# A change to a kernel

A Trainium2 kernel in raw Bass. Each change is traced through the code before it is run; then its result is given, and at the end why.

## The inputs

From the reference program:

~~~python
kernel_name = 'mk_gnn_resnorm_d4_gnn_r16_a76f2f'
~~~

The reference program's inputs, by name, type and shape:

~~~text
x: float32 [6250, 256]
src: int32 [100000]
dst: int32 [100000]
edge_attr_128: float32 [100000, 128]
edge_weight: float32 [100000]
L0_gnn_W: float32 [256, 256]
L0_gnn_b: float32 [256]
L1_gnn_W1: float32 [256, 256]
L1_gnn_b1: float32 [256]
L1_gnn_W2: float32 [256, 256]
L1_gnn_b2: float32 [256]
L1_gnn_eps: float32 []
L1_gnn_gamma: float32 [256]
L1_gnn_beta: float32 [256]
L2_gnn_eps: float32 [1]
L2_gnn_W1: float32 [256, 256]
L2_gnn_b1: float32 [256]
L2_gnn_g1: float32 [256]
L2_gnn_be1: float32 [256]
L2_gnn_W2: float32 [256, 256]
L2_gnn_b2: float32 [256]
L2_gnn_g2: float32 [256]
L2_gnn_be2: float32 [256]
L3_gnn_w_W: float32 [256, 256]
L3_gnn_w_b: float32 [256]
L3_gnn_ew_W: float32 [128, 256]
L3_gnn_ew_b: float32 [256]
L3_gnn_a_W: float32 [768, 1]
L3_gnn_a_b: float32 [1]
~~~

## The kernel

This version passes the check below. Parts that the changes do not touch are left out, as marked.

~~~python
from contextlib import ExitStack
import concourse.bass as bass
from concourse import mybir
P = 128
ALU = mybir.AluOpType
ACT = mybir.ActivationFunctionType
F32 = mybir.dt.float32
I32 = mybir.dt.int32
BF16 = mybir.dt.bfloat16
U8 = mybir.dt.uint8
AX_X = mybir.AxisListType.X
N_NODES = 6250
# ... lines 13 to 24 left out
G = 8
RG = 4
R = G * RG
BIN = 16
FULL = BIN * P
SLOTS = T * BIN
SUMS = SLOTS + T
GROUPS = SLOTS // G
ROUNDS = (T - 1) // 2
PADS = T * FULL - N_EDGES
MOST_SLOTS = (N_EDGES + T * (P - 1)) // P
ITERS = -(-MOST_SLOTS // R)
# ... lines 37 to 47 left out
RING_USES = [-(-GROUPS // RG), -(-GROUPS // RG), GROUPS // RG, GROUPS // RG, 0]
assert PADS >= 0 and CH <= P and CH % BIN == 0 and GROUPS % RG == 2 and 2 * G == BIN and R == 2 * BIN
# ... lines 50 to 66 left out
NJ = -(-T // 2)
# ... lines 68 to 73 left out
def wait(eng, sem, n):
    if not isinstance(n, int) or n > 0:
        eng.wait_ge(sem, n)
# ... lines 77 to 111 left out
def quarters(r):
    return range(2, RG) if isinstance(r, int) and r < 0 else range(RG)
def group_of(r, k):
    return r * RG + (k + 2)
def bin_of(r, k):
    return r * 2 + (1 + k // 2)
def sums_until(layer, r, k):
    return r * (2 * BIN + 2) + (layer * SUMS + (BIN + 1) * (1 + k // 2) + (k % 2) * (G + 1))
# ... lines 120 to 126 left out
def ring_group_3(b, u, k):
    return b, u * RG + k
# ... lines 129 to 131 left out
def gnn_program(nc, a, out):
    with ExitStack() as ctx:
# ... lines 134 to 143 left out
        tile_src = sb("tile_src", [P, SUMS + 1], I32)
        tile_dst = sb("tile_dst", [P, SUMS + 1], I32)
# ... lines 146 to 156 left out
        ident = sb("ident", [P, P])
        iota = sb("iota", [P, P])
        ones = sb("ones", [P, P])
        before = sb("before", [P, P])
# ... lines 161 to 248 left out
        bin_tile = [tile[:, 0:SUMS].rearrange("p (b i) -> p b i", i=BIN + 1) for tile in (tile_src, tile_dst)]
        table_at = [flat_dst[:, 400:400 + SUMS], z1[:, 128:128 + SUMS]]
# ... lines 251 to 258 left out
        ps = ctx.enter_context(nc.psum_tensor("ps", [P, 8, 512], F32))
# ... lines 260 to 263 left out
        def y_pair(j, i):
            bank = 6 if isinstance(j, int) and j >= NJ - 2 else 5
            return ps[:, bank, i * D:(i + 1) * D]
# ... lines 267 to 277 left out
        names = """units_known pads_set list_ready list_in list_psum listed cross_ready lanes_ready chain_psum
# ... lines 279 to 285 left out
          idx_token sel_ready summed added eps_ready
# ... lines 287 to 290 left out
        sem = {n: ctx.enter_context(nc.semaphore(n)) for n in names.split()}
# ... lines 292 to 310 left out
        def ring_filled(layer, r, k):
            n = (2 + k) % RG
            return gathered[n], r * (16 * G) + 16 * G * (layer * RING_USES[n] + 1 + (2 + k) // RG)
        def ring_slots_3(e):
            return slice(e % RG3 * G, (e % RG3 + 1) * G)
        def ring_filled_3(b, e):
            n = e % RG3
            return gathered[n], b * (RG * 16 * G) + 16 * G * (3 * RING_USES[n] + e // RG3 + 1)
# ... lines 319 to 347 left out
        def _(sp):
# ... lines 349 to 356 left out
            sp.dma_start(bc[:, 0, :], a["L0_gnn_b"].rearrange("(a d) -> a d", a=1).to_broadcast([P, D])).then_inc(sem["weights_in"], 16)
            sp.dma_start(ewW[:, :], a["L3_gnn_ew_W"]).then_inc(sem["weights_in"], 16)
            aw = a["L3_gnn_a_W"].rearrange("n o -> (n o)")
            sp.dma_start(bc[:, 1, :], aw[2 * D:3 * D].rearrange("(a d) -> a d", a=1).to_broadcast([P, D])).then_inc(sem["weights_in"], 16)
            sp.dma_start(bc[:, 2, :], a["L3_gnn_ew_b"].rearrange("(a d) -> a d", a=1).to_broadcast([P, D])).then_inc(sem["weights_in"], 16)
# ... lines 362 to 365 left out
            with nc.allow_non_contiguous_dma(reason="a few hundred words, once"):
# ... lines 367 to 370 left out
                for c, v in ((EPS1, a["L1_gnn_eps"]), (EPS2, a["L2_gnn_eps"]), (AB, a["L3_gnn_a_b"])):
                    sp.dma_start(col[:, c:c + 1], v.rearrange("(a d) -> a d", a=1).to_broadcast([P, 1])).then_inc(sem["cols_in"], 16)
# ... lines 373 to 394 left out
            def load_weights(w1, w2, vectors):
# ... lines 396 to 398 left out
                for j, v in enumerate(vectors):
                    sp.dma_start(bc[:, j, :], v.rearrange("(a d) -> a d", a=1).to_broadcast([P, D])).then_inc(sem["weights_in"], 16)
# ... lines 401 to 435 left out
        def _(pool):
            pool.memset(ones[:, :], 1.0).then_inc(sem["consts"], 1)
            pool.memset(ident[:, :], 0.0).then_inc(sem["consts"], 1)
# ... lines 439 to 446 left out
            pool.affine_select(out=ident[:, :], in_=ident[:, :], compare_op=ALU.not_equal, fill=1.0, base=0,
# ... lines 448 to 494 left out
            def fetch_list_3():
# ... lines 496 to 500 left out
                for c in range(UC):
# ... lines 502 to 504 left out
                    pool.tensor_tensor(keys, keys, unit_tile[0:n, c:c + 1].to_broadcast([n, P]), ALU.subtract).then_inc(sem["lanes_ready"], 1)
            def gather(layer):
# ... lines 507 to 509 left out
                wait(pool, sem["summed"], layer * SUMS)
                rows, groups = (ring_3, RG3) if layer == 3 else (ring, RG)
                depth = groups * G
                for s in range(SLOTS3 if layer == 3 else SLOTS):
# ... lines 514 to 517 left out
                    if s >= depth:
                        used = s - depth
                        pool.wait_ge(sem["summed"], layer * SUMS + (used + 1 if layer == 3 else used + used // BIN + 2))
# ... lines 521 to 543 left out
        def _(act):
# ... lines 545 to 579 left out
            def edge_round(i, last=False):
                for u in range(ES):
                    if not (last and u == ES - 1):
# ... lines 583 to 587 left out
            edge_round(SITERS - 1, last=True)
# ... lines 589 to 598 left out
            def normalize_job(n, layer, which):
                def body(j):
# ... lines 601 to 609 left out
                    nc.scalar.activation(pair(ACC, j), ones[:, 0:1].to_broadcast([P, in_job(j) * D]), ACT.Copy,
# ... lines 611 to 655 left out
            def weigh(r, k):
                g, q = group_of(r, k), k % 2
                wait(act, sem["one_ready"], g + 1)
                wait(act, sem["summed"], sums_until(2, r, k - 1))
# ... lines 660 to 742 left out
            def exponentials(g, q):
                wait(act, sem["bias_ready"], g + 1)
                wait(act, sem["run_done"], g - 1)
                wait(act, sem["added"], g * G + (3 * SUMS - G))
# ... lines 747 to 751 left out
            def copy_probs(g, q):
                wait(act, sem["p_psum"], g + 1)
                wait(act, sem["summed"], g * G + (3 * SUMS - G))
# ... lines 755 to 771 left out
            def attend_round(i, b, u):
                last = isinstance(i, int) and i == ITERS - 1
                inside = not isinstance(i, int) or i >= JOB_LAG
                for k in range(RG):
                    g = i * RG + k
                    if not last or k + 1 < RG:
                        exponentials(g + 1, (k + 1) % 2)
                    if not last or k + 1 < RG:
                        copy_probs(g + 1, (k + 1) % 2)
                    if not last or k + 3 < RG:
# ... lines 782 to 802 left out
        def _(pe):
# ... lines 804 to 810 left out
            def order_tiles(n):
# ... lines 812 to 815 left out
                nc.tensor.transpose(ps[0:T, 7, 200:200 + P], row_key, ident[:, :]).then_inc(sem["endT_psum"], 1)
# ... lines 817 to 824 left out
                nc.tensor.matmul(ps[:, 7, 400:400 + T], cols[0:T, 31:32].to_broadcast([T, P]), of_place, start=True, stop=True)
                nc.tensor.matmul(ps[:, 7, 340:340 + T], cols[0:T, 3:4].to_broadcast([T, P]), of_place, start=True,
# ... lines 827 to 835 left out
                for bank, at, val in ((6, 400, bins[0:T, 1:2]), (6, 450, cols[0:T, 17:18]), (7, 400, bins[0:T, 7:8])):
                    nc.tensor.matmul(ps[:, bank, at:at + T], val.to_broadcast([T, P]), ident[0:T, 0:T], start=True, stop=True)
# ... lines 838 to 847 left out
            def turn_list(n):
                for c in (UC, *range(UC)):
                    pe.wait_ge(fetched[c], 16 * (n + 1))
                    m = T if c == UC else CH
                    bank, at = list_home(n, c)
                    for f in range((4, 2)[n]):
                        mm = nc.tensor.transpose(ps[:, bank, at + f * m:at + (f + 1) * m], unit_rows[n][0:m, c, :, f], ident[0:m, 0:m])
                    mm.then_inc(sem["list_psum"], 1)
            def turn(phase, view):
                def body(b, q, nt):
                    wait(pe, sem["xT_sbuf"], b * 2 + (XS[phase] - 2))
                    src = tiles(view, b, nt)
                    for k in range(KC):
                        for j in range(nt):
                            mm = nc.tensor.transpose(ps[:, 2 * q + k, j * P:(j + 1) * P],
                                                     src[:, j, k * P:(k + 1) * P], ident[:, :])
# ... lines 864 to 884 left out
            for k in range(KC):
                for m in range(KC):
                    mm = nc.tensor.transpose(ps[:, 6, k * D + m * P:k * D + (m + 1) * P],
                                             W[:, m, k * P:(k + 1) * P], ident[:, :])
            mm.then_inc(sem["wT_psum"], 1)
            pe.wait_ge(sem["wT_ready"], 1)
            pe.wait_ge(sem["x_head"], 16)
            pe.wait_ge(sem["zeroed"], 5)
            pe.wait_ge(sem["split_ready"], 2)
            def first_rows(b, q, nt):
                if b * SB == HEAD_TILES:
                    pe.wait_ge(sem["x_in"], 32)
                turn(0, X)(b, q, nt)
                wait(pe, sem["xT_sbuf"], b * 2 + 2)
                rows_out(b, nt, lambda k, j: xT[:, q, k, j * P:(j + 1) * P], KC, 4, YB[0], bias16[:, 0, :])
                if b == 3:
                    counts(0)
            each_batch(first_rows)
            pe.wait_ge(sem["cols_in"], 16 * 12)
            for m in range(KC):
                mm = nc.tensor.transpose(ps[:, 6, m * P:(m + 1) * P], ewW[:, m * P:(m + 1) * P], ident[:, :])
            mm.then_inc(sem["ew_psum"], 1)
            pe.wait_ge(sem["lin_ready"], 2)
            for m in range(KC):
                nc.tensor.matmul(ps[:, 6, D:D + P], lin[:, m:m + 1].to_broadcast([P, P]), ewT[:, m * P:(m + 1) * P],
                                 start=(m == 0), stop=(m == KC - 1))
            for m in range(KC):
                mm = nc.tensor.matmul(ps[:, 6, D + P:D + P + 1], col[:, EWB + m:EWB + m + 1].to_broadcast([P, P]),
                                      lin[:, m:m + 1], start=(m == 0), stop=(m == KC - 1))
            mm.then_inc(sem["ew_psum"], 1)
            pe.wait_ge(sem["y_used"], NB)
            def turn_attr(i, u):
                q, n = u % 2, i * ES + u
                wait(pe, attr_in[u % AR], i * (32 * ES // AR) + 32 * (u // AR + 1))
                wait(pe, sem["attrT_sbuf"], n - 1)
                for j in range(EC):
                    mm = nc.tensor.transpose(ps[:, q, j * P:(j + 1) * P], attr[:, u % AR, j, :], ident[:, :])
                mm.then_inc(sem["attrT_psum"], 1)
            def edge_z(i, u):
                q, n = u % 2, i * ES + u
                wait(pe, sem["attrT_sbuf"], n + 1)
                wait(pe, sem["pay_ready"], n - 1)
                for j in range(EC):
                    o = ps[:, 2 + 2 * q + j // 2, (j % 2) * D:(j % 2 + 1) * D]
                    nc.tensor.matmul(o, ones16[:, :], bias16[:, 1, :], start=True, stop=False)
                    mm = nc.tensor.matmul(o, attrT[:, u % 4, j * P:(j + 1) * P], ewW[:, :], start=False, stop=True)
                mm.then_inc(sem["ez_psum"], 1)
            def edge_round(i, last=False):
                for u in range(ES):
                    if not (last and u == ES - 1):
                        turn_attr(i, u + 1)
                    edge_z(i, u)
            turn_attr(0, 0)
            edge_round(0)
            with pe.Fori(1, SITERS - 1) as i:
                edge_round(i)
            edge_round(SITERS - 1, last=True)
            order_tiles(0)
            order_slots_3()
            counts(1)
            order_tiles(1)
            pe.wait_ge(sem["tables_ready"], 2)
            pe.wait_ge(sem["pay_ready"], ESTEPS)
            pe.wait_ge(sem["attrT_sbuf"], ESTEPS)
            turn_list(0)
            def slot_sums(layer, r, k):
                g, n = group_of(r, k), sums_until(layer, r, k)
                first = 1 if k % 2 == 0 else 0
                wait(pe, *ring_filled(layer, r, k))
                wait(pe, sem["sel_ready"], g + (layer * GROUPS + 1))
                if first:
                    wait(pe, sem["cross_ready"], bin_of(r, k) + (layer * T + 1))
                    wait(pe, sem["added"], n - BIN)
                    nc.tensor.matmul(cross_sum, sel_x[:, :], ring[:, (2 + k) % RG * G, 0:D], start=True,
                                     stop=True).then_inc(sem["summed"], 1)
                for j in range(G):
                    if j % 2 == 0:
                        wait(pe, sem["added"], n + j - (G - 2))
                    nc.tensor.matmul(slot_sum(j), sel[:, k % 2, j, :], ring[:, (2 + k) % RG * G + j, 0:D],
                                     start=True, stop=True).then_inc(sem["summed"], 1)
            def slot_sums_3(g, q, b, e):
                wait(pe, *ring_filled_3(b, e))
                wait(pe, sem["sel_ready"], g + (3 * GROUPS + 1))
                for j in range(G):
                    n = g * G + (3 * SUMS + j)
                    if j % 2 == 0:
# ... lines 971 to 979 stand in the diff
                sums_round(r)
            pe.wait_ge(sem["added"], SUMS)
            turn_list(1)
            def turn_pair(layer, j):
                wait(pe, sem["job_in"], JB[layer] + j + 1)
                pe.wait_ge(sem["xT_sbuf"], XS[layer] + j)
                for k in range(KC):
                    for i in range(in_job(j)):
                        mm = nc.tensor.transpose(ps[:, 4, k * D + i * P:k * D + (i + 1) * P],
                                                 acc3[:, 2 * j + i, k * P:(k + 1) * P], ident[:, :])
                mm.then_inc(sem["xT_psum"], 1)
            def columns_pair(layer, j):
                n = in_job(j) * P
                pe.wait_ge(sem["xT_sbuf"], XS[layer] + j + 1)
                wait(pe, sem["z_sbuf"], 2 * (ZB[layer] + j))
                if layer == 1:
                    wait(pe, sem["y_used"], YB[1] + min(j, NJ - 2))
                for m in range(KC):
                    for k in range(KC):
                        mm = nc.tensor.matmul(ps[:, 5, m * D:m * D + n], W[:, k, m * P:(m + 1) * P],
                                              job_xT[layer][:, k * D:k * D + n], start=(k == 0), stop=(k == KC - 1))
                mm.then_inc(sem["z_psum"], 1)
            def rows_pair(j):
                pe.wait_ge(sem["z_sbuf"], 2 * (ZB[1] + j + 1))
                if j >= NJ - 1:
                    pe.wait_ge(sem["y_used"], YB[1] + j)
                for i in range(in_job(j)):
                    o = y_pair(j, i)
                    nc.tensor.matmul(o, ones16[:, :], bias16[:, 0, :], start=True, stop=False)
                    for k in range(KC):
                        mm = nc.tensor.matmul(o, job_z[:, k * D + i * P:k * D + (i + 1) * P], W[:, KC + k, :], start=False,
                                              stop=(k == KC - 1))
                mm.then_inc(sem["y_psum"], 1)
            for r in range(-1, ROUNDS):
                for k in quarters(r):
                    slot_sums(1, r, k)
                    j = r - 1
                    if j == 0 and k == 1:
                        pe.wait_ge(sem["weights_in"], WEIGHTS[1])
                        pe.wait_ge(sem["bias_split"], 1)
                    if j >= 0 and k == 1:
                        turn_pair(1, j)
                    if j >= 0 and k == 2:
# ... lines 1023 to 1028 stand in the diff
            rows_pair(NJ - 2)
            columns_pair(1, NJ - 1)
            rows_pair(NJ - 1)
            for r in range(-1, ROUNDS):
                for k in quarters(r):
                    slot_sums(2, r, k)
                    j = r - 1
                    if j == 0 and k == 1:
                        pe.wait_ge(sem["weights_in"], WEIGHTS[2])
                    if j >= 0 and k == 1:
# ... lines 1039 to 1044 stand in the diff
            def turn_list_3(c):
                n = min(P, SLOTS3 - c * P)
                pe.wait_ge(sem["lanes_ready"], c + 1)
                for i, f in enumerate((0, 1, 3)):
                    mm = nc.tensor.transpose(list_3(c, i), rows_3[c][0:n, :, f], ident[0:n, 0:n])
                mm.then_inc(sem["list_psum"], 1)
            pe.wait_ge(sem["added"], 3 * SUMS)
            for c in range(UC - 1):
                turn_list_3(c)
            def slot_tiles_3():
                pe.wait_ge(sem["past_ready"], 1)
                h = SLOTS3 // 2
                nc.tensor.matmul(ps[:, 2, 0:h], ones[0:T, :], past_3[:, 0:h], start=True, stop=True)
                nc.tensor.matmul(ps[:, 3, 0:h], ones[0:T, :], past_3[:, h:], start=True, stop=True).then_inc(sem["past_psum"], 1)
            def lin2b(b, q, nt):
                if b == 4:
                    pe.wait_ge(sem["listed"], 2 * UC + 1)
                    turn_list_3(UC - 1)
                if b == 1:
                    pe.wait_ge(sem["listed"], 2 * UC + 6)
                if b == 8:
                    slot_tiles_3()
                pe.wait_ge(sem["bn_applied"], (b + 1) * KC)
                columns_out(b, q, nt, lambda k: ztf[:, k, nodes(b, nt * P)], KC, ZB["2b"])
            each_batch(lin2b)
            def turn_back(b, q, nt):
                pe.wait_ge(sem["bn_applied"], (NB + b + 1) * KC)
                wait(pe, sem["back_used"], b - 1)
                for j in range(nt):
                    for k in range(KC):
                        c = (j % 2) * D + k * P
                        src = ztf[:, k, nodes(b, nt * P)][:, j * P:(j + 1) * P]
                        mm = nc.tensor.transpose(ps[:, 2 * q + j // 2, c:c + P], src, ident[:, :])
                mm.then_inc(sem["back_psum"], 1)
            each_batch(turn_back)
            pe.wait_ge(sem["back_used"], NB)
            pe.wait_ge(sem["weights_in"], WEIGHTS[3])
            def node_rows(b, q, nt):
                wait(pe, sem["rows_done"], b + (ROWS[2] + 1))
                turn(3, acc3)(b, q, nt)
                wait(pe, sem["xT_sbuf"], b * 2 + (XS[3] + 2))
                rows_out(b, nt, lambda k, j: xT[:, q, k, j * P:(j + 1) * P], 0, 4, YB[3])
            each_batch(node_rows)
            pe.wait_ge(sem["s1_ready"], 1)
            nc.tensor.transpose(ps[0:T, 6, 0:P], s1[:, :], ident[:, :]).then_inc(sem["c_psum"], 1)
            pe.wait_ge(sem["c_ready"], 1)
            h = SLOTS3 // 2
            for j in range(2):
                nc.tensor.matmul(ps[:, 4 + j, 0:h], before[0:T, :], reset[0:T, j * h:(j + 1) * h], start=True,
                                 stop=True).then_inc(sem["c_psum"], 1)
            pe.wait_ge(sem["c_ready"], 4)
            def turn_logits(g, q):
                wait(pe, sem["mask_logit"], g + 1)
                wait(pe, sem["sel_ready"], g + (3 * GROUPS - 1))
                for j in range(G):
                    mm = nc.tensor.transpose(att_bank(q)[:, j * P:(j + 1) * P], logit[:, j, :], ident[:, :])
                mm.then_inc(sem["t_psum"], 1)
            def turn_probs(g, q):
                wait(pe, sem["probT_ready"], (g + 1) * G)
                for j in range(G):
                    mm = nc.tensor.transpose(att_bank(q)[:, j * P:(j + 1) * P], probT[:, j, :], ident[:, :])
                mm.then_inc(sem["p_psum"], 1)
            turn_logits(0, 0)
            turn_logits(1, 1)
            turn_probs(0, 0)
            slot_sums_3(0, 0, 0, 0)
            turn_logits(2, 0)
            def attend_round(i, b, u):
                last = isinstance(i, int) and i == ITERS - 1
                for k in range(RG):
# ... lines 1115 to 1123 stand in the diff
            chain = {"dve_chain": 0, "branch_chain": 0}
            linked = ["dve_chain"]
            def link(ins):
                n = linked[0]
                chain[n] += 1
                ins.then_inc(sem[n], 1)
                dve.wait_ge(sem[n], chain[n])
            v = nc.vector
            link(v.memset(X[:, T - 1, :], 0.0))
            v.memset(key[0][96:P, :], NO_NODE).then_inc(sem["zeroed"], 1)
            v.memset(key[1][96:P, :], NO_NODE).then_inc(sem["zeroed"], 1)
            v.memset(run[0][96:P, :], 0.0).then_inc(sem["zeroed"], 1)
            v.memset(attr[96:P, :, :, :], 0.0).then_inc(sem["zeroed"], 1)
            v.memset(next_key[:, :], NO_NODE).then_inc(sem["zeroed"], 1)
            for rec in (meta_src, meta_dst):
                link(v.memset(rec[:, 0:5, :], 0.0))
                v.memset(rec[:, 0:5, 1], NO_EDGE).then_inc(sem["pads_set"], 1)
            dve.wait_ge(sem["keys_in"], KEYS_IN)
            dve.wait_ge(sem["consts"], 5)
            link(v.tensor_copy(pay_src[:, :, 2], run[0]))
            link(v.tensor_copy(pay_src[:, :, 0], key[1]))
            link(v.tensor_copy(pay_src[:, :, 1], key[0]))
            def tile_counts(n, which):
                link(v.tensor_scalar(ibuf, key[which], 7, None, ALU.arith_shift_right))
                link(v.tensor_copy(bucket, ibuf))
                if n == 1:
                    link(v.tensor_tensor(run[0][:, 0:COLS - 1], bucket[:, 1:], bucket[:, 0:COLS - 1], ALU.is_lt))
                    link(v.tensor_scalar(next_key[:, :], next_key[:, :], 7, None, ALU.arith_shift_right))
                    link(v.tensor_copy(unordered[:, 0:1], next_key[:, :]))
                    link(v.tensor_tensor(run[0][:, COLS - 1:], unordered[:, 0:1], bucket[:, COLS - 1:], ALU.is_lt))
                    link(v.tensor_reduce(unordered[:, 1:2], run[0], AX_X, ALU.add))
                with dve.Fori(0, T) as b:
                    v.tensor_scalar(mask[:, bass.ds(b, 1), :].rearrange("p o c -> p (o c)"), bucket,
                                    iota[:, bass.ds(b, 1)], None, ALU.is_equal, ALU.add,
                                    accum_out=small[:, which, bass.ds(b, 1)]).then_inc(sem["counted"], 1)
                dve.wait_ge(sem["prefix"], n + 1)
                link(v.tensor_copy(small[:, 5, :], ps[:, 7, 0:T]))
                if n == 1:
                    v.tensor_scalar(seen[:, :], ps[:, 7, 120:121], 1.0, None, ALU.min).then_inc(sem["order_known"], 1)
                    dve.wait_ge(sem["order_known"], 1)
                v.tensor_copy(small[:, 2, :], ps[:, 7, 64:64 + T]).then_inc(sem["prefix_out"], 1)
                dve.wait_ge(sem["prefix_out"], n + 1)
            def cut(into, x, add=0.0):
                link(v.tensor_scalar(small[:, 3, :].bitcast(I32), x, add, None, ALU.add))
                link(v.tensor_scalar(small[:, 3, :].bitcast(I32), small[:, 3, :].bitcast(I32), 7, None, ALU.arith_shift_right))
                link(v.tensor_copy(into, small[:, 3, :].bitcast(I32)))
            def bases():
                link(v.tensor_tensor_scan(row_starts, ones[:, 0:T], small[:, 2, :], 0.0, ALU.mult, ALU.add))
                link(v.tensor_tensor(row_starts, row_starts, small[:, 2, :], ALU.subtract))
                link(v.scalar_tensor_tensor(small[:, 5, :], small[:, 5, :], float(FRONT - 1), row_starts, ALU.add, ALU.add))
            def spare_rows():
                link(v.tensor_scalar(mv[:, 1, 5:6], lane_no[:, :], float(COLS), float(LIST - EP * COLS), ALU.mult, ALU.add))
                link(v.tensor_scalar(pos, slot_no[:, 0:COLS], mv[:, 1, 5:6], None, ALU.add))
            def order_rows(n):
                end = slice(T - 1, T)
                cut(row_units, small[:, 2, :], float(P - 1))
                link(v.tensor_scalar(row_units, row_units, 1.0, None, ALU.max))
                link(v.tensor_copy(row_whole, small[:, 2, :]))
                link(v.tensor_scalar(row_whole[:, end], row_whole[:, end], float(PADS), None, ALU.add))
                link(v.tensor_scalar(row_from, row_whole, -float(FULL), 0.0, ALU.add, ALU.max))
                link(v.tensor_scalar(row_need, row_whole, -1.0, float(FULL), ALU.mult, ALU.add))
                link(v.tensor_scalar(row_need, row_need, 0.0, None, ALU.max))
                for total, part in ((row_filled, row_from), (row_line, row_need)):
                    link(v.tensor_tensor_scan(total, ones[:, 0:T], part, part[:, end], ALU.mult, ALU.add))
                    link(v.tensor_copy(total[:, end], part[:, end]))
                link(v.tensor_tensor(row_from, row_filled, row_from, ALU.subtract))
                link(v.tensor_scalar(row_flag, row_whole, float(FULL), None, ALU.is_le))
                link(v.tensor_tensor(row_line, row_line, row_need, ALU.subtract))
                link(v.tensor_tensor(row_line, row_line, row_filled, ALU.subtract))
                link(v.tensor_tensor(row_line, row_line, row_flag, ALU.mult))
                link(v.tensor_tensor(row_line, row_line, row_filled, ALU.add))
                link(v.scalar_tensor_tensor(row_key, row_line, 128.0, iota[:, 0:T], ALU.mult, ALU.add))
                link(v.tensor_scalar(row_key[:, end], row_key[:, end], -float(T), None, ALU.add))
                v.scalar_tensor_tensor(row_key, row_flag, 64.0, row_key, ALU.mult, ALU.add).then_inc(sem["ends_ready"], 1)
                dve.wait_ge(sem["ends_ready"], n + 1)
            def col_of(i, n=1):
                return cols[0:T, i:i + n]
            ONE, NEED, UNITS, ID, SUPPLY, STARTS, WHOLE, FLAG, FILLED, LINE, FROM, KEY = range(12)
            ORDER, NEEDED, BEGIN, GIVER, GIVEN, A, B = range(12, 19)
            PLACE, GIVER_PLACE, OWN, OWN_AT, GIVER_AT, OWN_FIRST, GIVER_FIRST, MIXED, ID2, GIVER2, BEGIN3, END3, AT3, ID3 = range(20, 34)
            def order_tiles(n):
# ... lines 1205 to 1286 left out
                link(v.tensor_copy(table_at[n][:, SLOTS:SUMS], ps[:, 6, 450:450 + T]))
# ... lines 1288 to 1328 left out
            def take_list(n):
# ... lines 1330 to 1333 left out
                link(v.tensor_tensor(given[:, 1, :], given[:, 1, :], table_at[n][:, SLOTS:SUMS], ALU.subtract))
                for c in range(UC):
                    dve.wait_ge(sem["list_psum"], n * (UC + 1) + c + 2)
                    bank, at = list_home(n, c)
                    found = ps[:, bank, at:at + fields * CH].rearrange("p (f s) -> p f s", f=fields)
# ... lines 1339 to 1366 left out
            def rank_block(which, block, c0, c1):
                base = (which * (len(BLOCKS) - 1) + block) * T
                for b in range(T):
# ... lines 1370 to 1372 left out
                    v.tensor_tensor_scan(run[b % 2][:, c0:c1], ones[:, 0:1].to_broadcast([P, c1 - c0]), mask[:, b, c0:c1],
# ... lines 1374 to 1384 left out
            def rows_from(bank, b, nt, into, add, signal):
                src = psf[:, 512 * bank:512 * bank + nt * D].rearrange("p (t d) -> p t d", d=D)
# ... lines 1387 to 1441 left out
            def select(layer, r, k):
# ... lines 1443 to 1445 left out
                else:
                    wait(dve, sem["summed"], sums_until(layer, r, k - 1))
                into, done = (other, "one_ready") if layer == 2 else (sel[:, k % 2, :, :], "sel_ready")
                v.tensor_tensor(into, node_no.rearrange("p (o e) -> p o e", o=1).to_broadcast([P, G, P]),
                                m[:, bass.ds(g * G, G), 1:2].to_broadcast([P, G, P]), ALU.is_equal).then_inc(sem[done], 1)
                if k % 2 == 0:
                    b = bin_of(r, k)
                    lane = lane_x[layer % 2][:, bass.ds(b, 1)]
                    if layer == 2:
                        weight = m[:, bass.ds(g * G, 1), 2:3].rearrange("p o f -> p (o f)")
                        wait(dve, sem["summed"], sums_until(2, r, k - 1))
# ... lines 1457 to 1466 left out
            def accumulate(layer, r, k):
                first = 1 if k % 2 == 0 else 0
                into = registers((tile_src, tile_dst, tile_src)[layer], sums_until(0, r, k), G + first)
                n = sums_until(layer, r, k)
                if first:
                    dst = ACC[:, bass.ds(into[0], D)]
                    wait(dve, sem["summed"], n + 1)
                    wait(dve, sem["added"], n)
                    v.tensor_tensor(dst, cross_sum, dst, ALU.add).then_inc(sem["added"], 1)
                for j in range(G):
# ... lines 1477 to 1479 left out
                    wait(dve, sem["added"], n + first + j)
                    v.tensor_tensor(dst, slot_sum(j), dst, ALU.add).then_inc(sem["added"], 1)
            def aggregate(layer, r, during):
                last = isinstance(r, int) and r == ROUNDS - 1
                inside = not isinstance(r, int) or r >= 1
                for k in quarters(r):
                    if not (last and k == RG - 1):
                        if k < RG - 1:
# ... lines 1488 to 1493 left out
            def aggregate_all(layer, during):
# ... lines 1495 to 1497 left out
                dve.wait_ge(sem["added"], (layer + 1) * SUMS)
# ... lines 1499 to 1617 left out
            def over_batch(vec, nt):
                return vec.rearrange("p (o d) -> p o d", o=1).to_broadcast([P, nt, D])
# ... lines 1620 to 1697 left out
            def edge_values(i, k, b, e):
                g = i * RG + k
# ... lines 1700 to 1708 left out
            def maxima(i, k, s):
                g, q = i * RG + k, k % 2
# ... lines 1711 to 1731 left out
            def after(i, k, n):
                return (i, k + n) if k + n < RG else (i + 1, k + n - RG)
            def attend(i, k, b, u, last):
                g, q = i * RG + k, k % 2
                into = tile_sums(tile_src, i, k)
                dve.wait_ge(sem["corr_ready"], g + 1)
                for j in range(G):
                    n = i * R + (3 * SUMS + k * G + j)
# ... lines 1740 to 1742 left out
                    wait(dve, sem["added"], n)
                    v.scalar_tensor_tensor(dst, dst, corr[:, q, j:j + 1], slot_sum(j), ALU.mult,
                                           ALU.add).then_inc(sem["added"], 1)
                    if 2 <= j <= MAX_STEPS + 2 and (not last or k + 2 < RG):
                        maxima(*after(i, k, 2), j - 2)
                    if j == 3 and (not last or k + 3 < RG):
# ... lines 1749 to 1774 left out
            def attend_round(i, b, u):
                last = isinstance(i, int) and i == ITERS - 1
                inside = not isinstance(i, int) or i >= JOB_LAG
                for k in range(RG):
                    attend(i, k, b, u, last)
# ... lines 1780 to 1793 left out
            dve.wait_ge(sem["added"], 3 * SUMS + SLOTS3)
# ... lines 1795 to 1823 left out
~~~

## The check

Each version is built for the chip and then run in the instruction-level simulator with its race detector on. The run must end, and the outputs must be finite and agree with the reference within bounds. A version can fail by a data race, a semaphore race, a deadlock, NaN or inf, wrong values, a read of memory that it has not written, or a refusal by the build. The simulator fills memory that was never written with NaN and refuses most reads of bytes that still belong to an earlier tile.

## Change 1, to the kernel above

~~~diff
--- before.py
+++ after.py
@@ -971,9 +971,18 @@
                         wait(pe, sem["added"], n - G + min(2, G - j))
                     nc.tensor.matmul(slot_sum(j), sel[:, q, j, :], ring_3[:, ring_slots_3(e), 0:D][:, j, :],
                                      start=True, stop=True).then_inc(sem["summed"], 1)
+            def keep_warm(bank):
+                nc.tensor.matmul(ps[:, bank, :].rearrange("p (j e) -> p j e", e=P), ident[:, :],
+                                 ident[:, :].rearrange("p (o e) -> p o e", o=1).to_broadcast([P, 4, P]), start=True, stop=True)
+            def warm_until_next(layer, r, k):
+                n = sums_until(layer, r, k) + (1 if k % 2 == 0 else 0)
+                for bank in range(4):
+                    wait(pe, sem["added"], n + 2 * bank + 2)
+                    keep_warm(bank)
             def sums_round(r):
                 for k in quarters(r):
                     slot_sums(0, r, k)
+                    warm_until_next(0, r, k)
             for r in range(-1, 1):
                 sums_round(r)
             with pe.Fori(1, ROUNDS) as r:
@@ -1023,6 +1032,8 @@
                         columns_pair(1, j)
                     if j >= 0 and k == 3:
                         rows_pair(j)
+                    if j < 0 or k < 2:
+                        warm_until_next(1, r, k)
             turn_pair(1, NJ - 2)
             columns_pair(1, NJ - 2)
             turn_pair(1, NJ - 1)
@@ -1039,6 +1050,8 @@
                         turn_pair(2, j)
                     if j >= 0 and k == 2:
                         columns_pair(2, j)
+                    if j < 0 or k != 2:
+                        warm_until_next(2, r, k)
             for j in (NJ - 2, NJ - 1):
                 turn_pair(2, j)
                 columns_pair(2, j)
@@ -1115,9 +1128,14 @@
                     g = i * RG + k
                     if not last or k + 1 < RG:
                         turn_probs(g + 1, (k + 1) % 2)
+                        keep_warm(0)
                         slot_sums_3(g + 1, (k + 1) % 2, *ring_group_3(b, u, k + 1))
                     if not last or k + 3 < RG:
                         turn_logits(g + 3, (k + 1) % 2)
+                    if not last or k + 1 < RG:
+                        wait(pe, sem["added"], (g + 1) * G + (3 * SUMS + 2))
+                        keep_warm(0)
+                        keep_warm(0)
             all_rounds_3(pe, attend_round)
         @block.vector
         def _(dve):
~~~

### Trace

1. The diff, hunk by hunk.
 - Hunk 1 adds `keep_warm(bank)`, a full-bank fp32 matmul of `ident` into `ps[:, bank, :]` with no increment. It also adds `warm_until_next`, which waits on `added` and writes banks 0 to 3, and calls it after each layer-0 `slot_sums`.
 - Hunk 2 calls `warm_until_next(1, r, k)` for `j < 0 or k < 2`.
 - Hunk 3 calls `warm_until_next(2, r, k)` for `j < 0 or k != 2`.
 - Hunk 4, in layer 3's `attend_round` on PE, adds `keep_warm(0)` between `turn_probs(g + 1)` and `slot_sums_3(g + 1)`. After `turn_logits` it adds a wait on `added` and two more `keep_warm(0)`.

2. Are the operands of `keep_warm` legal? The output is `[P, 4, 128]` in one bank, 512 fp32 = 2 KiB. The Trainium skill on PSUM limits one matmul output to one bank, so it just fits. The stationary operand is `ident` `[128, 128]`, and the moving operand is `ident` broadcast to 4 x 128 = 512 columns, the stated maximum. `ident` is written by Pool (`memset`, `affine_select`), and PE already transposes with it in `order_tiles` and `turn_attr` before these calls. With `start=True, stop=True` nothing of the old content is needed. This closes on the 512-column limit.

3. Which banks hold the slot sums? The definition of `slot_sum` is left out. The waits come in pairs: `if j % 2 == 0: wait(pe, sem["added"], n + j - (G - 2))`, which frees the earlier slots j and j+1 together. Eight slots of D columns, two per bank (`y_pair` places `i * D` with i in 0 and 1 in one bank), take four banks. The new code's own count, two `added` per bank over `range(4)`, says the same: bank m holds slots 2m and 2m+1, starting at bank 0. `list_home` and `cross_sum` are left out as well.

4. Does `warm_until_next` wait far enough? Take layer 0, r = -1, k = 2: `sums_until` = -34 + 17*2 = 0, and with the cross sum n = 1. DVE's `accumulate` adds the cross sum (`added` = 1), then slot j makes `added` = 2 + j. Bank 0 needs slots 0 and 1, so `added` = 3; the code waits for n + 2 = 3. Bank 3 needs slot 7, 9; the code waits 1 + 6 + 2 = 9.
 - Middle trip, r = 5, k = 1: `sums_until` = 170 + 17 + 9 = 196, no cross sum; bank 0 waits for 198, and slots 0 and 1 bring it to 198.
 - Last trip, T = 49, ROUNDS = 24, SUMS = 833: r = 23, k = 3 gives 782 + 43 = 825; bank 3 waits for 833, exactly SUMS.
 So each bank is rewritten only after DVE's adds out of it completed. The next `slot_sums` follows on the same queue, and the skill's PSUM page says that matmul writes land in issue order.

5. Could these waits close a cycle? PE stalls until DVE has added the whole of group k. `accumulate` for k waits on `summed` values that `slot_sums` for k has already issued. A visible `select` for k+1 waits only on `sums_until(layer, r, k)` or earlier, also issued. The job work DVE or ACT may do in between needs `turn_pair` (issued before the warm at k = 1), `columns_pair` (at k = 2, before the layer-2 warm at k = 3) or the previous round's `rows_pair`. Lines 1488 to 1493 of `aggregate` are left out, so the exact interleaving cannot be read. No cycle appears in what is printed.

6. Layer 1 skips the warm at k = 2 and 3 when j >= 0. Does that leave a later warm unprotected? At the next k = 0 the warm waits for `added` counts of its own group, which are higher than everything before. Cumulative counts cover the skipped groups.

7. Now layer 3. PE's preamble ends with
 `turn_logits(0, 0)`, `turn_logits(1, 1)`, `turn_probs(0, 0)`, `slot_sums_3(0, 0, 0, 0)`, `turn_logits(2, 0)`. So group 0's slots 0 and 1 are in bank 0 when the rounds begin.
 Trip g = 0, k = 0: `turn_probs(1, 1)`, then `keep_warm(0)`, then `slot_sums_3(1, ...)`. The wait that protected bank 0 is inside `slot_sums_3`: for g = 1, j = 0, `n - G + min(2, G - j)` = 8 + 3*SUMS - 8 + 2 = 3*SUMS + 2. It stands after the new `keep_warm(0)`.

8. Does anything before that first `keep_warm(0)` imply `added >= 3*SUMS + 2`?
 - `turn_probs(1)` waits `probT_ready >= 16`, which the ACT side raises. `exponentials(1)` waits `bias_ready >= 2`, `run_done >= 0`, and `added >= 1*G + 3*SUMS - G` = 3*SUMS. That is zero adds of group 0. `copy_probs(g)` is a later consumer of `p_psum`, and its `summed` wait for group 1 asks 3*SUMS, also nothing of DVE's reads.
 - Could `bias_ready >= 2` come only out of `attend(0)`? In `attend`, `maxima(*after(i, k, 2), j - 2)` handles group g + 2, so `attend(0)` makes the maxima of group 2. Groups 0 and 1 belong to the preamble before it.
 - `turn_logits(2, 0)` waits `mask_logit >= 3` and `sel_ready >= 3*GROUPS + 1`. `attend` starts group k + 3 at j == 3, so groups 0 to 2 are prepared earlier. Neither wait follows an add.
 The preamble bodies and lines 747 to 751 are left out, but every printed wait stops at 3*SUMS.

9. The opposite side: DVE's `attend(0, 0, ...)` waits `corr_ready >= 1` and `added >= 3*SUMS`, then reads `slot_sum(0)` in `v.scalar_tensor_tensor(dst, dst, corr[:, q, j:j + 1], slot_sum(j), ...)`. It reads bank 0 for j = 0 and 1 while PE is free to run `keep_warm(0)` into the same bank. The write has no order after the read, and nothing makes the read wait for the write. The skill's PSUM page calls a TensorE write against a VectorE read of one bank x quadrant a collision; here they also share bytes, and slots 0 and 1 could be replaced by identity columns.

10. Do later trips repeat it? At the end of trip g = 0 the code waits `added >= 1*8 + 3*SUMS + 2`, which is group 1's slots 0 and 1, before two warms. Trip g = 1's `keep_warm(0)` comes after that wait on the same queue, so bank 0 is drained. At a round boundary, k = 3 of a round that is not last also waits, so the next k = 0 is covered. Only the very first trip lacks the wait, since `slot_sums_3(0, ...)` stands in the preamble without one behind it.

11. Weighing. Layers 0 to 2 hold by exact counts. The first `keep_warm(0)` of layer 3 overwrites group 0's slots 0 and 1 with no wait on their adds. The race detector should meet this unordered pair on bank 0; wrong values would be the second symptom on schedules where PE goes first. The forecast is a data race.

Verdict before the run: it fails with a data race (chance of passing: 6 in 100).

### Result

The version failed with a data race.

~~~text
PsumBankConflict: PSUM bank conflict (core 0): PE WRITE(ps) and the earlier DVE READ(ps) both use PSUM bank 0, partitions 0-31, and nothing orders them: the earlier instruction is DVE instruction #6929 and engine PE is only synchronized with DVE instructions through #6927.
Prior Instruction I-37180 : DVE TensorScalarPtr out=[dt.float32@X_set:R[DVE_tmp_37178][[12544, 128], [1, 256]]] in=[dt.float32@X_set:R[DVE_tmp_37178][[12544, 128], [1, 256]], dt.float32@corr_set+1:[[16, 128], [1, 1]], dt.float32@ps_set+256:[[4096, 128], [1, 256]]] op0=AluOpType.mult reverse0=False op1=AluOpType.add reverse1=False apply_transpose=False is_tensor_scalar_addr=False is_scalar_tensor_tensor=True is_tensor_tensor_scan=False negate_second_output=False  update:S[added]++1
Current Instruction I-26112 :  PE Matmult out=[dt.float32@ps_set:[[4096, 128], [1, 512]]] in=[dt.float32@ident_set:[[128, 128], [0, 4], [1, 128]], dt.float32@ident_set:[[128, 128], [1, 128]]] start_tensor_calc=True stop_tensor_calc=True tile_size=(128, 128) tile_position=(0, 0) 
~~~

## Trying a fix

Step 8 found it. `corr_set+1` and `ps_set+256` fit q = 0, j = 1, the slot-1 add; #6928, likely slot 0's, is also past PE's #6927. The first layer-3 `keep_warm(0)` needs `added` at 3 * SUMS + 2 before it, where only `slot_sums_3` now waits.

~~~diff
--- before.py
+++ after.py
@@ -1129,4 +1129,5 @@
                     if not last or k + 1 < RG:
                         turn_probs(g + 1, (k + 1) % 2)
+                        wait(pe, sem["added"], g * G + (3 * SUMS + 2))
                         keep_warm(0)
                         slot_sums_3(g + 1, (k + 1) % 2, *ring_group_3(b, u, k + 1))
~~~

At g = 0 the new wait asks for 3 * SUMS + 2, both adds out of bank 0. `slot_sums_3(1, ...)` already asks for that count before its first matmul, with no PE instruction between, so this wait brings no new cycle. Later trips find the count reached. What remains is the trailing wait for group g + 1, whose producers are partly left out and which the first fault may have hidden; a cycle there looks unlikely. Chance of passing: 88 in 100.

The patched version passed the check.

The run confirms that the patched order on bank 0 is accepted and that the trailing wait, which rests partly on left-out lines, closes no cycle in the simulator; the version was not run on a chip. The patch cures the fault. One clause before the run is too strong: between the new wait and the old one stand `keep_warm(0)` and the first two waits of `slot_sums_3`. None of them raises a semaphore, so asking for the same count earlier still adds no cycle. The patch gives up only the chance to write bank 0 before group 0's first two adds, and keeps every warm-up call. No run tested the four hunks apart.

## Why change 1 failed

The rule is in the message (same bank, nothing orders the two) and in the Trainium skill's PSUM page. Before the change, the next slot sum into bank 0 was group 1's first, behind its own wait for both adds. By that page the result on a chip could be wrong too: a TensorE write meeting a VectorE read of one bank and quadrant raises an error and spoils the read, and an early write replaces the sums (not run).

The trace in hindsight. The forecast was right. Steps 7 and 8 decided it: the guarding wait sits inside `slot_sums_3`, behind the new write, and the printed waits ahead of it stop at 3*SUMS. Step 10 rightly limits the gap to the first trip. Recounted: 198 for r = 5, k = 1; 825 and 833 for r = 23, k = 3; 3*SUMS + 2 for g = 1. Step 8 rests on left-out lines for who raises `probT_ready` and for the preamble of groups 0 to 2; the message settles that slot 1's read is unordered, and names slot 1 only, not slot 0. Steps 3 and 5 rested on the left-out `slot_sum` and on the left-out lines of `aggregate`; the patched version keeps the warm-up calls of layers 0 to 2, so the check met no fault there.

To carry over. When a filler matmul is added to a PSUM bank in front of a call whose own first wait guards that bank, check that a wait passed before the filler on its queue, its own or an earlier one, covers every read of what the bank still holds. Check the first trip above all, where no previous trip's tail has waited.
